# A change to a kernel

A Trainium2 kernel in raw Bass. Each change is traced through the code before it is run; then its result is given, and at the end why.

## The inputs

From the reference program:

~~~python
kernel_name = 'mk_xattn_ffn_d2_seqx_r8_35ece4'
~~~

The reference program's inputs, by name, type and shape:

~~~text
x: float32 [16, 128, 128]
ctx_1024: float32 [16, 120, 128]
L0_xattn_Wq: float32 [128, 128]
L0_xattn_bq: float32 [128]
L0_xattn_Wk: float32 [128, 128]
L0_xattn_bk: float32 [128]
L0_xattn_Wv: float32 [128, 128]
L0_xattn_bv: float32 [128]
L0_xattn_Wo: float32 [128, 128]
L0_xattn_bo: float32 [128]
L0_xattn_w1: float32 [64, 3]
L0_xattn_b1: float32 [64]
L0_xattn_w2: float32 [64, 64]
L0_xattn_b2: float32 [64]
L0_xattn_w3: float32 [1, 64]
L0_xattn_b3: float32 [1]
L0_ffn_norm_scale: float32 [128]
L0_ffn_w_router: float32 [8, 128]
L0_ffn_w_up: float32 [8, 512, 128]
L0_ffn_w_down: float32 [8, 128, 256]
L1_xattn_Wq: float32 [8, 128, 128]
L1_xattn_bq: float32 [8, 128]
L1_xattn_Wk: float32 [8, 128, 128]
L1_xattn_bk: float32 [8, 128]
L1_xattn_Wv: float32 [8, 128, 128]
L1_xattn_bv: float32 [8, 128]
L1_xattn_Wc: float32 [128, 1024]
L1_xattn_bc: float32 [128]
L1_ffn_router_w: float32 [128, 8]
L1_ffn_router_b: float32 [8]
L1_ffn_W1: float32 [8, 128, 64]
L1_ffn_b1: float32 [8, 64]
L1_ffn_W2: float32 [8, 64, 128]
L1_ffn_b2: float32 [8, 128]
~~~

## The kernel

This version passes the check below. Parts that the changes do not touch are left out, as marked.

~~~python
import math
from contextlib import ExitStack
import numpy as np
import concourse.bass as bass
from concourse import mybir
F32 = mybir.dt.float32
F32R = mybir.dt.float32r
BF16 = mybir.dt.bfloat16
U32 = mybir.dt.uint32
ALU = mybir.AluOpType
ACT = mybir.ActivationFunctionType
AX_X = mybir.AxisListType.X
P = 128
NB, LQ, LK, D = 16, 128, 120, 128
H0, DK0 = 16, 8
DH0 = 64
NE = 8
# ... lines 18 to 36 left out
GROUPS = NB // SEQS
class Part:
    def __init__(self, first, seqs, first_tile, first_row):
        self.first, self.seqs, self.of = first, seqs, slice(first, first + seqs)
        self.slots, self.region = 2 * seqs, seqs * LQ
        self.first_tile, self.tiles = first_tile, 2 * seqs + NE - 1
        self.first_row, self.rows = first_row, NE * self.region + (NE - 1) * P
        self.end_tile = first_tile + self.tiles
PART0 = Part(0, 7, 0, 0)
PARTS = (PART0, Part(PART0.seqs, NB - PART0.seqs, PART0.tiles, PART0.rows))
MOST = PARTS[1].seqs
# ... lines 48 to 53 stand in the diff
def part_of(b):
    return int(b >= PARTS[1].first)
def residue(c):
    return 2 * (c % 2) + c // 2
def token_at(p):
    return CLASSES * (p % CLASS) + residue(p // CLASS)
def key_at(slot):
    c, j = divmod(slot, CLASS)
    return CLASSES * j + residue(c) if j < KEYS_OF else LK - 1
def window_mask():
    mask = np.full((P, 4 * P), NEG, np.float64)
    for p in range(P):
        at = 0
        for n, dil in enumerate(DILATIONS):
            count = np.zeros(LK)
            for o in range(K1):
                position = token_at(p) + (o - (K1 - 1) // 2) * dil
                if 0 <= position < LQ:
                    count[min(position, LK - 1)] += 1
            width = (P, P // 2, CLASS, CLASS)[n]
            left = count.copy()
# ... lines 75 to 99 left out
    cols, at, parts = {}, 0, []
# ... lines 101 to 110 left out
def software_pipeline(eng, stages, n=NB, peel=4):
    assert peel == n or all(lag <= peel - 2 for lag, _ in stages) and (n - peel) % 2 == 0
    def step(b, parity):
        for lag, stage in stages:
            if not isinstance(b, int) or 0 <= b - lag < n:
                stage(b - lag, (parity - lag) % 2)
    for b in range(peel):
        step(b, b % 2)
    if n > peel:
        with eng.Fori(0, (n - peel) // 2) as i:
            for parity in range(2):
                step(i * 2 + (peel + parity), parity)
    for b in range(n, n + peel):
        step(b, b % 2)
def reused(eng, sem, b, per=1):
    if not isinstance(b, int) or b >= 2:
        eng.wait_ge(sem, (b - 1) * per)
def build(nc, cols, t, out):
    with ExitStack() as ctx:
# ... lines 130 to 137 left out
        psum = ctx.enter_context(nc.psum_tensor("psum", [P, 8, 512], F32))
        BANK_KEEP, BANK_TAIL = 7, 6
# ... lines 140 to 148 left out
        qT = sb("qT", [P, NB, LQ])
# ... lines 150 to 152 left out
        xT, (x_hi,) = shared("xT", [P, NB, LQ], [("x_hi", [P, NB, LQ], F32R)])
        scored, (x_lo,) = shared("scored", [P, 8 * BH], [("x_lo", [P, NB, LQ], F32R)])
# ... lines 155 to 177 left out
        router1 = sb("router1", [P, NE])
# ... lines 179 to 199 left out
        xnT = sb("xnT", [P, 2, LQ])
        work, (gm, _) = shared("work", [P, 13552], [
            ("gm", [P, 2, SEQS, LQ], F32R), ("work_rest", [P, 13552 - 2 * SEQS * LQ], F32)])
        def area(at, n):
            return work[:, at:at + n]
        W_UP, W_DN, W_L1, W_C = 2048, 6144, 8192, 11264
        upN = area(W_UP, 4096).rearrange("p (t d) -> p t d", d=D)
        dnN = area(W_DN, 2048).rearrange("p (e h) -> p e h", e=NE)
        l1N = area(W_L1, 3072).rearrange("p (w h d) -> p w h d", w=3, h=H1)
        wcN = area(W_C, 1024).rearrange("p (h e) -> p h e", h=H1)
        wcT = area(W_C + 1024, 1024).rearrange("p (h o) -> p h o", h=H1)
# ... lines 211 to 219 left out
        mrow = wa[:, 0:GROUP0 * LQ].bitcast(BF16).rearrange("p (z c) -> p z c", z=2)
        vpad = wa[0:LK, 2048:3328].rearrange("p (z g c) -> p z g c", z=2, g=4)
        opad = sb("opad", [LK, 160])
        qexp = area(0, 1024).rearrange("p (z i q) -> p z i q", z=2, i=GROUP0)
        probT = area(4096, 4096)[0:LK].rearrange("p (z h q) -> p z h q", z=2, h=H0)
        rden = area(2048, 256).rearrange("p (z q) -> p z q", z=2)
        oT = area(2304, 256).rearrange("p (z q) -> p z q", z=2)
        xrow = scored.rearrange("p (b d) -> p b d", b=NB)
        mparts = sb("mparts", [P, 2, 2, LQ], BF16)
        def c_part(at, shape):
            return c_area[:, at:at + shape[0] * shape[1]].rearrange("p (z c) -> p z c", z=shape[0])
        ct_x, ct_xT, ct_silu, ct_h = c_part(0, (RING_C, D)), c_part(512, (2, P)), c_part(768, (2, HID0)), c_part(1280, (2, HID0))
        ct_y = c_part(2304, (RING_C, D))
        ct_w = area(0, 1024).rearrange("p (z c) -> p z c", z=2)
        y_rows = c_part(2816, (2 * RING_C, D)).rearrange("p (r j) d -> p r j d", j=2)
        W_RC = 1024
        rc_width = cols["upto"][1] - cols["tri"][0]
        rconst = area(W_RC, rc_width)
        def rc(name):
            at = cols["tri"][0]
            return rconst[:, cols[name][0] - at:cols[name][1] - at]
        def halves(i, n=P):
            return area(W_RC + rc_width + 64 * i, n // 2).bitcast(BF16)
        tri_b, ones_b = halves(0), halves(1)
        region_all = halves(2, 2 * NB * NE)[0:1]
        region_b = (region_all[:, 0:PARTS[0].slots * NE], region_all[:, PARTS[0].slots * NE:])
        picked_all = halves(4, 2 * NB * NE)
        picked = [picked_all[:, 2 * p.first * NE:2 * (p.first + p.seqs) * NE].rearrange("p (i e) -> p i e", e=NE) for p in PARTS]
        zeros = area(13320, D)
        rows_at = sb("rows_at", [P, 2, 2 * MOST], U32)
# ... lines 250 to 256 stand in the diff
        h1 = wa[:, 0:1024].rearrange("p (z c) -> p z c", z=2)
        yacc = wa[:, 1536:2048].rearrange("p (s d) -> p s d", s=SEQS)
        b2l = wa[:, 3200:3328]
        gates_f = wa[:, 2944:3200].rearrange("p (h c) -> p h c", h=2)
        hg = [of.rearrange("p (m c) -> p m c", m=H1_TILES) for of in (c_area[:, 0:2048], area(1024, 2048))]
        expert_rows = wa[:, 7424:7936].rearrange("p (m c) -> p m c", m=H1_TILES)
        lg = small[:, 1, 0:P].rearrange("p (b e) -> p b e", b=NB)
        mx8 = small[:, 1, P:2 * P].rearrange("p (b e) -> p b e", b=NB)
        ix8 = sb("ix8", [P, NB, 8], U32)
        rt = sb("rt", [P, 6, NB])
        bias_rows = small[:, 3, :].rearrange("p (i d) -> p i d", i=2)
        oh = small[:, 0, :].rearrange("p (j b e) -> p j b e", j=2, b=NB)
        mscratch = nc.dram_tensor("mscratch", (2, NB, H0, LQ), BF16, kind="Internal").ap()
# ... lines 270 to 274 left out
        def banks(a, n, parts=P):
            return psum[0:parts, a:a + n, :]
        keep = psum[:, BANK_KEEP, :]
        logits1 = keep[:, 256:384].rearrange("p (b e) -> p b e", b=NB)
        rank_ps = [keep[:, 512 - p.slots * NE:512] for p in PARTS]
        total_ps = [keep[0:1, 192:192 + p.slots * NE] for p in PARTS]
        in_c = (area(13184, 12).rearrange("p (z s) -> p z s", z=2), area(13196, 4).rearrange("p (z s) -> p z s", z=2),
                area(13200, 8).rearrange("p (z s) -> p z s", z=2),
                c_area[:, 3840:4096].rearrange("p (z d) -> p z d", z=2), None)
        names = ("bn6", "mv", "rstd", "xn", "xnT")
        buffers = {ph: dict(zip(names, in_c if ph == "c" else (bn6, mv, rstd, xn, xnT))) for ph in "bcd"}
# ... lines 286 to 291 stand in the diff
        def class_rows(c):
            return slice(CLASS * c, CLASS * (c + 1))
        def half_rows(e):
            return slice(P // 2 * e, P // 2 * (e + 1))
        heads_at = ((slice(0, 2), 0, P), (slice(2, 4), 2 * P, P // 2), (slice(4, 8), 3 * P, CLASS))
        def by_head(a, z, kind):
            heads, at, width = heads_at[kind]
            n = heads.stop - heads.start
            return a[:, z, at:at + n * width].rearrange("p (h s) -> p h s", h=n)
        def of_head(a, z, h):
            kind = 0 if h < 2 else 1 if h < 4 else 2
# ... lines 303 to 321 left out
        tails = {ph: {n: sem(f"{ph}t_{n}") for n in ("bn", "ag", "pool", "xn", "tp", "ev", *{"b": ("lg", "xr"), "c": (), "d": ("lg", "keep")}[ph])}
                 for ph in "bcd"}
        mrow_zero = sem("mrow_zero")
        r_dve = sem("r_dve")
# ... lines 326 to 335 left out
        d_kps, d_keys_dve, d_keys_act, d_s, d_sm, d_max, d_exp, d_rs, d_a, d_tp, d_aT, d_vwp, d_vw, d_y, d_x = (
            sem("d_" + n) for n in ("kps", "keys_dve", "keys_act", "s", "sm", "max", "exp", "rs", "a", "tp", "aT", "vwp", "vw", "y", "x"))
# ... lines 338 to 358 left out
        def _(sp):
# ... lines 360 to 418 left out
            late = [
                (cst[:, slice(*cols["window"])], t["consts"][:, slice(*cols["window"])]),
                (router1[:, :], t["L1_ffn_router_w"]),
# ... lines 422 to 428 left out
            assert len(late) == N_LATE
            for dst, src in late:
# ... lines 431 to 439 left out
            def load_m(b, z):
                reused(sp, b_s, b)
# ... lines 442 to 445 left out
            software_pipeline(sp, [(0, load_m)])
# ... lines 447 to 500 left out
        def weight_copies(ns, eng, groups):
            for g in groups:
# ... lines 503 to 508 left out
                elif g < UP_GROUPS:
                    ns.mul(dst, src, nscale).then_inc(wt_act, 1)
                else:
                    ns.copy(dst, src).then_inc(wt_act, 1)
        def group_copied(eng, g):
            if g in DVE_GROUPS:
                eng.wait_ge(wt_dve, copied_by_dve(g))
            else:
                eng.wait_ge(wt_act, g + 1 - copied_by_dve(g))
        E_SLOTS = GROUPS * H1_TILES
        EARLY_SLOTS = {NB + 1: (0, 1), NB + 2: (2, 3), NB + 3: (4, 5), NB + 4: (6,)}
# ... lines 520 to 526 stand in the diff
        SCATTERS = {ROUTE_B + 1: range(2), ROUTE_B + 2: range(2, 4), ROUTE_B + 3: range(4, 6), ROUTE_B + 4: range(6, 9),
                    ROUTE_B + 5: range(9, 12), ROUTE_B + 6: range(12, 14)}
        def tile_pipeline(stages, lag=5):
            for n in range(TILES + lag):
                for late, stage in stages:
                    if 0 <= n - late < TILES or late == 0:
                        stage(n - late)
        def c_step(n, late):
            b, odd = divmod(n - C_FIRST - late, 2)
            return b if not odd and 0 <= b < PART0.seqs else None
        def d_step(b, late):
            at = b - 2 - late
            return PART0.seqs + at if 0 <= at < PARTS[1].seqs else None
        @block.scalar
        def _(act):
# ... lines 542 to 557 left out
            def a_project(b, z):
                act.wait_ge(a_qkv, b + 1)
                reused(act, a_s, b, 2)
                reused(act, a_qkeep, b)
                nc.scalar.activation(qs[:, z, :], psum[:, 1, 0:LQ], ACT.Identity, bias=bq0,
                                     accum_out=qsum[:, bass.ds(b, 1)]).then_inc(a_q, 1)
                nc.scalar.activation(kT[:, b, :], psum[:, 1, LQ:LQ + LK], ACT.Identity, bias=bk0,
                                     accum_out=ksum[:, bass.ds(b, 1)]).then_inc(a_k, 1)
            def a_turned(b, z):
                act.wait_ge(a_tps, b + 1)
                reused(act, a_qkv, b)
                reused(act, a_ctx, b)
                nc.scalar.copy(xc[:, z, :], psum[:, 0, 0:LQ + LK]).then_inc(a_xc, 1)
            def a_values(b, z):
                act.wait_ge(a_qkv, b + 1)
                nc.scalar.copy(v0[:, b, :], psum[0:LK, 1, LQ + LK:LQ + LK + D]).then_inc(a_v, 1)
            def a_softmax(half):
                def run(b, z):
                    act.wait_ge(a_neg, b * 2 + half + 1)
                    if half == 0:
                        reused(act, a_bn, b, 2)
# ... lines 579 to 584 left out
            software_pipeline(act, [(1, a_turned), (3, a_softmax(0)), (3, a_softmax(1)), (1, a_project), (1, a_values)],
                              peel=NB)
# ... lines 587 to 599 left out
            def b_softmax(half):
                def run(b, z):
                    act.wait_ge(b_s, b + 1)
                    if half == 0:
                        reused(act, b_od, b)
# ... lines 605 to 609 left out
            def tail_evict(ph):
                of = buffers[ph]
                s = tails[ph]
                def run(b, z):
                    act.wait_ge(s["tp"], b + 1)
                    if ph == "c":
                        if b == 0:
                            act.wait_ge(kept, 1)
                        nc.scalar.activation(xT[:, b, :], turned_at(ph, b), ACT.Identity, bias=ident[:, P - 1:P], scale=eps[:, 2:3]
                                             ).then_inc(s["ev"], 1)
# ... lines 620 to 626 stand in the diff
                        nc.scalar.copy(of["xnT"][:, z, :], turned_at(ph, b)).then_inc(s["ev"], 1)
                return run
            def b_logits(b, z):
                act.wait_ge(tails["b"]["lg"], b + 1)
                nc.scalar.copy(lg[:, b, :], scored_at("b", b)).then_inc(b_lk, 1)
            def b_halves(step):
                if step == NB - 5:
                    act.wait_ge(ld_late, 16 * (N_LATE + 1))
                    nc.scalar.copy(w1_hi[:, :], ew1.rearrange("p n f -> p (n f)")).then_inc(rounded, 1)
                elif step == NB - 4:
                    nc.scalar.copy(rows_r[:, :, :], expert_rows).then_inc(rounded, 1)
                elif step == NB + 1:
                    nc.scalar.activation(nat0[:, 3, 0:1], eps[:, 1:2], ACT.Silu)
            act.wait_ge(wt_dve, copied_by_dve(C_GROUPS - 1))
            software_pipeline(act, [(6, b_logits), (1, b_softmax(0)), (1, b_softmax(1)), (5, tail_evict("b")),
                                    (7, lambda b, z: b_halves(b + 7))], peel=NB)
            staged = {}
            def ct_weights(n):
# ... lines 645 to 648 left out
                nc.scalar.copy(ct_w[:, n % 2, :], upT[:, bass.ds(e * UP_TILES, UP_TILES), :].rearrange("p t c -> p (t c)")
# ... lines 650 to 652 left out
                nc.scalar.activation(ct_silu[:, n % 2, :], psum[:, n % 2, HID0:2 * HID0], ACT.Silu).then_inc(ct_si, 1)
            def ct_result(n):
                act.wait_ge(ct_dn, n + 1)
                if n >= RING_C:
                    act.wait_ge(st_ct[n % RING_C], 16 * (n // RING_C))
                nc.scalar.copy(ct_y[:, n % RING_C, :], psum[:, 4, 0:D]).then_inc(ct_ye, 1)
            def ct_tail(n):
                b = c_step(n, 5)
                if b is not None:
                    tail_evict("c")(b, b % 2)
# ... lines 663 to 670 stand in the diff
                for h in range(H1):
                    e = nc.scalar.activation(of_head(e1, z, h), of_head(s1, z, h), ACT.Exp, bias=d8[:, z, 0, h:h + 1],
                                             accum_out=d8[:, z, 1, h:h + 1])
                e.then_inc(d_exp, 1)
            def e_gelu(v):
                act.wait_ge(e_h, v + 1)
                if v >= 2:
                    act.wait_ge(e_hg, v - 1)
                nc.scalar.activation(h1[:, v % 2, :], psum[:, v % 2, :], ACT.Gelu, bias=b1e[:, v % H1_TILES:v % H1_TILES + 1]
                                     ).then_inc(e_g, 1)
            def e_early(step):
                if step == NB:
                    nc.scalar.activation(small[0:DH0, 6, 0:1], b1c[0:DH0], ACT.Gelu)
                for v in EARLY_GELUS.get(step, ()):
                    e_gelu(v)
            def d_aT_copy(b, z):
                act.wait_ge(d_tp, b + 1)
                reused(act, d_y, b)
                nc.scalar.copy(a1T[:, z], psum[:, 2 + z, :]).then_inc(d_aT, 1)
            def d_ctail(b, z):
                c = d_step(b, TURN_C)
                if c is not None:
# ... lines 693 to 701 left out
            def d_next_keys(b, z):
# ... lines 703 to 706 left out
            software_pipeline(act, [(1, d_vw_copy), (2, d_aT_copy), (TAIL_D, tail_evict("d")), (0, d_ctail), (1, d_softmax),
                                    (0, d_next_keys), (7, lambda b, z: e_early(b + 7))], peel=NB)
# ... lines 709 to 711 left out
        def _(pool):
# ... lines 713 to 733 left out
            def a_keep_context(b, z):
                pool.wait_ge(a_xc, b + 1)
                to = ctxS[:, b, :].rearrange("p (e a j) -> p e a j", e=2, a=2)
                last = xc[:, z, LQ + LK - 1:LQ + LK]
                nc.gpsimd.tensor_copy(to[:, :, :, KEYS_OF:CLASS], last.unsqueeze(2).unsqueeze(3).to_broadcast([P, 2, 2, CLASS - KEYS_OF]))
                nc.gpsimd.tensor_copy(to[:, :, :, 0:KEYS_OF], xc[:, z, LQ:LQ + LK].rearrange("p (j a e) -> p e a j", a=2, e=2)
# ... lines 740 to 748 left out
            def a_expand(b, z):
                pool.wait_ge(a_k, b + 1)
                reused(pool, a_s, b, 2)
# ... lines 752 to 754 left out
            software_pipeline(pool, [(1, a_keep_context), (1, a_expand), (1, a_keep), (3, a_keep_max)], peel=6)
            pool.wait_ge(ld_w, 16 * N_W)
            for c, factor in enumerate((1.0 / (LQ * LK * math.sqrt(DK0)), -1.0 / LQ, 1.0 / LQ)):
# ... lines 758 to 764 left out
            def tail_rstd(ph):
                of = buffers[ph]
                s = tails[ph]
                def run(b, z):
                    pool.wait_ge(s["ag"], b + 1)
                    if ph == "b":
                        reused(pool, s["xr"], b)
# ... lines 772 to 780 left out
                    reused(pool, s["xn"], b)
# ... lines 782 to 785 left out
            def tail_keep(ph):
                of = buffers[ph]
                s = tails[ph]
                def run(b, z):
                    pool.wait_ge(s["ev"], b + 1)
                    nc.gpsimd.tensor_copy(x_hi[:, b, :], of["xnT"][:, z, :]).then_inc(x_rounded[ph], 1)
                    pool.wait_ge(x_rounded[ph], b + 1)
                    nc.gpsimd.tensor_tensor(x_lo[:, b, :], of["xnT"][:, z, :], x_hi[:, b, :].bitcast(F32), ALU.subtract
                                            ).then_inc(s["keep"], 1)
                return run
            def b_stage(b, z):
                reused(pool, b_od, b)
# ... lines 798 to 803 left out
            nc.gpsimd.memset(wa[:, 0:GROUP0 * LQ], 0.0).then_inc(mrow_zero, 1)
# ... lines 805 to 807 left out
            def scatter(h, i):
# ... lines 809 to 811 left out
                b = PARTS[h].first + i % PARTS[h].seqs
                nc.gpsimd.indirect_dma_start(by_expert[:, :], bass.IndirectOffsetOnAxis(rows_at[:, h, i:i + 1], 0),
                                             xrow[:, b, :], None).then_inc(scattered[h], 16)
            def weight_exp(h):
# ... lines 816 to 818 left out
                nc.gpsimd.tensor_tensor(ew_t[:, 0, of], euler[:, 0:PARTS[h].seqs], rt[:, 0, of], ALU.pow).then_inc(k_exp, 1)
# ... lines 820 to 822 left out
            software_pipeline(pool, [(0, b_stage), (3, tail_rstd("b")), (3, b_scatter)], peel=NB)
# ... lines 824 to 846 left out
            def gather(b):
                h, r = part_of(b), b % RING_C
                if b == PARTS[h].first:
                    for s in range(RING_C):
                        pool.wait_ge(st_ct[s], 16 * len(range(s, PARTS[h].end_tile, RING_C)))
                if b >= RING_C:
                    pool.wait_ge(c_added, b - RING_C + 1)
                for j in range(2):
                    i = j * PARTS[h].seqs + b - PARTS[h].first
                    nc.gpsimd.indirect_dma_start(y_rows[:, r, j, :], None, by_expert[:, :],
# ... lines 857 to 862 stand in the diff
                    b = PARTS[h].first + at - 1 - h
                    tail_rstd("c")(b, b % 2)
            for k in range(PARTS[0].seqs + 1):
                c_gather(k, 0)
                c_tail(k, 0)
            def d_add_bias(b, z):
                if b == 0:
                    pool.wait_ge(l1_dve, L1_DONE)
                pool.wait_ge(tails["c"]["xn"], b + 1)
                nc.gpsimd.tensor_tensor(x[:, b, :], x[:, b, :], bias_rows[:, 0, :], ALU.add).then_inc(d_xb, 1)
            def gate_exp(half):
                of = slice(ROUTED * half, ROUTED * (half + 1))
                pool.wait_ge(k_diff, len(PARTS) + half + 1)
                nc.gpsimd.tensor_tensor(rt[:, 1, of], euler[:, 0:ROUTED], rt[:, 0, of], ALU.pow).then_inc(k_exp, 1)
            software_pipeline(pool, [(0, lambda b, z: c_gather(b, 1)), (0, lambda b, z: c_tail(b, 1)),
                                     (0, d_add_bias), (NORM_D, tail_rstd("d")), (TAIL_D, tail_keep("d")), (0, e_biases),
                                     (7, lambda b, z: gate_exp(0) if b + 7 == NB - 2 else None)], peel=NB)
            gate_exp(1)
        @block.vector
        def _(dve):
# ... lines 883 to 911 left out
            def a_norm(b, z):
                reused(dve, a_tps, b)
# ... lines 914 to 920 left out
            def a_rowmax(half):
                def run(b, z):
                    dve.wait_ge(a_s, b * 2 + half + 1)
                    if half == 0:
                        reused(dve, a_exp, b, 2)
                        reused(dve, a_nkeep, b)
# ... lines 927 to 941 left out
            software_pipeline(dve, [(0, a_norm), (3, a_rowmax(0)), (4, a_stats(1)), (3, a_rowmax(1)), (3, a_stats(0))], peel=NB)
# ... lines 943 to 985 left out
            def b_expand(b, z):
                reused(dve, b_s, b)
                nc.vector.scalar_tensor_tensor(out=qexp[:, z], in0=qT[:, b, :].unsqueeze(1).to_broadcast([P, GROUP0, LQ]),
                                               scalar=invtT[:, bass.ds(b, 1)],
                                               in1=groupmask.unsqueeze(2).to_broadcast([P, GROUP0, LQ]),
                                               op0=ALU.mult, op1=ALU.mult).then_inc(b_qexp, 1)
            def b_recip(b, z):
                dve.wait_ge(b_od, b + 1)
                reused(dve, b_oT, b)
                nc.vector.reciprocal(rden[:, z, :], psum[:, 4, LQ:2 * LQ]).then_inc(b_rden, 1)
            def b_norm(b, z):
                dve.wait_ge(b_rden, b + 1)
                reused(dve, b_y, b)
                nc.vector.tensor_tensor(oT[:, z, :], psum[:, 4, 0:LQ], rden[:, z, :], ALU.mult).then_inc(b_oT, 1)
# ... lines 1000 to 1007 left out
            def tail_stats(ph, ready):
                of = buffers[ph]
                s, stats_wait = tails[ph], carrier()
                def run(b, z, count=None):
                    stats_wait(b, (ready, b + 1 if count is None else count), (s["ag"], b - 1))
                    nc.vector.bn_stats(of["bn6"][:, z, :], x[:, b, :]).then_inc(s["bn"], 1)
                return run
            def tail_aggr(ph):
                of = buffers[ph]
                s, stats_wait, pool_per = tails[ph], carrier(), 3 if ph == "b" else 2
                def run(b, z):
                    stats_wait(b, (s["bn"], b + 1), (s["pool"], (b - 1) * pool_per), (s["xr" if ph == "b" else "xn"], b - 1))
                    nc.vector.bn_aggr(of["mv"][:, z, :], of["bn6"][:, z, :]).then_inc(s["ag"], 1)
                return run
            def tail_norm(ph):
                of = buffers[ph]
                s, pool_per, at = tails[ph], *((3, 0) if ph == "b" else (2, 1))
                def run(b, z):
                    dve.wait_ge(s["pool"], (b + 1) * pool_per)
                    if ph == "b":
                        reused(dve, b_x, b)
                    else:
                        reused(dve, s["tp"], b)
                    nc.vector.tensor_scalar(of["xn"][:, z, :], x[:, b, :], of["mv"][:, z, 0:1], of["rstd"][:, z, at:at + 1],
                                            ALU.subtract, ALU.mult).then_inc(s["xn"], 1)
                return run
            def tail_rms(b, z):
                s = tails["b"]
# ... lines 1036 to 1049 left out
            def highest_logits(first, stop):
                dve.wait_ge(b_lk, stop)
                for b in range(first, stop):
                    i = nc.vector.max(mx8[:, b, :], lg[:, b, :])
                k_done(i)
                k_after()
                for b in range(first, stop):
                    i = nc.vector.max_index(ix8[:, b, :], mx8[:, b, :], lg[:, b, :])
                k_done(i)
            def pick_experts(h):
                of, seqs = PARTS[h].of, PARTS[h].seqs
# ... lines 1061 to 1065 left out
                nc.vector.tensor_tensor(picked[h].rearrange("p (j b) e -> p j b e", j=2),
                                        iota.unsqueeze(1).unsqueeze(1).to_broadcast([P, 2, seqs, NE]),
                                        rt[:, 4:6, of].unsqueeze(3).to_broadcast([P, 2, seqs, NE]), ALU.is_equal
# ... lines 1069 to 1079 left out
            def tile_table(h, piece):
# ... lines 1081 to 1087 left out
                filled, sums = square(152, NE, p.seqs), square(232, NE, NE)
                past, before = square(296, tiles, NE), square(512, tiles, NE)
                if piece == 0:
                    k_done(nc.vector.tensor_reduce(number, total_ps[h].rearrange("p (i e) -> p e i", e=NE), AX_X, ALU.add))
                    k_after()
                    k_done(nc.vector.tensor_tensor(filled, number.unsqueeze(2).to_broadcast([1, NE, p.seqs]),
                                                   rc("tile_ends")[0:1, 0:p.seqs].unsqueeze(1).to_broadcast([1, NE, p.seqs]),
# ... lines 1095 to 1141 left out
            def b_table(step):
                for piece in PIECES_AT.get(step, ()):
                    tile_table(0, piece)
                if step == NB + 3:
                    highest_logits(PARTS[1].of.start, NB - 1)
            software_pipeline(dve, [(0, b_expand), (3, b_residual), (3, tail_stats("b", b_x1)), (4, tail_norm("b")),
                                    (4, tail_rms), (2, b_add_bias), (2, b_recip),
                                    (3, tail_aggr("b")), (2, b_norm), (0, b_route),
                                    (7, lambda b, z: b_table(b + 7))], peel=NB)
            pick_experts(1)
            r_done, r_after = counted(r_dve)
# ... lines 1153 to 1158 stand in the diff
                r_after()
                for b in range(of.start, of.stop):
                    i = nc.vector.max(mx8[:, b, :], lg[:, b, :])
                r_done(i)
            def route_experts(half):
                of = slice(ROUTED * half, ROUTED * (half + 1))
                r_after()
                nc.vector.tensor_tensor(rt[:, 0, of], mx8[:, of, 1], mx8[:, of, 0], ALU.subtract).then_inc(k_diff, 1)
                for b in range(of.start, of.stop):
                    i = nc.vector.max_index(ix8[:, b, :], mx8[:, b, :], lg[:, b, :])
# ... lines 1169 to 1172 left out
                for j in range(2):
                    r_done(nc.vector.tensor_tensor(oh[:, j, of], iota.unsqueeze(1).to_broadcast([P, ROUTED, NE]),
                                                   rt[:, 4 + j, of].unsqueeze(2).to_broadcast([P, ROUTED, NE]), ALU.is_equal))
            def route_weights(half):
                of = slice(ROUTED * half, ROUTED * (half + 1))
# ... lines 1178 to 1184 left out
                for j in range(2):
                    r_done(nc.vector.tensor_tensor(oh[:, j, of], oh[:, j, of],
                                                   rt[:, 3 - j, of].unsqueeze(2).to_broadcast([P, ROUTED, NE]), ALU.mult))
# ... lines 1188 to 1201 left out
            def e_mask(g):
# ... lines 1203 to 1205 left out
                nc.vector.tensor_tensor(gm[:, at], gT[:, half, :].bitcast(F32).unsqueeze(1).to_broadcast([P, SEQS, LQ]),
                                        own[:, at, :].unsqueeze(2).to_broadcast([P, SEQS, LQ]), ALU.mult).then_inc(e_gm, 1)
# ... lines 1208 to 1225 left out
                                        ).then_inc(ct_hm, 1)
            def c_combine(b, z):
                if b == PARTS[part_of(b)].first:
                    expert_weights(part_of(b))
                dve.wait_ge(ld_y[b % RING_C], 32 * (b // RING_C + 1))
                dve.wait_ge(b_x, b + 1)
                k_done(nc.vector.scalar_tensor_tensor(out=x[:, b, :], in0=y_rows[:, b % RING_C, 0, :],
                                                      scalar=ew_t[:, 2, b:b + 1], in1=x[:, b, :],
                                                      op0=ALU.mult, op1=ALU.add))
                k_after()
# ... lines 1236 to 1247 stand in the diff
                    if b is not None:
                        for stage in stages:
                            stage(b, b % 2)
            tile_pipeline([(0, lambda n: ct_turned(n) if n < TILES else None), (1, ct_product), (0, ct_route),
                           (0, c_parts)])
            def d_keys(p, half):
                dve.wait_ge(d_kps, 2 * p + half + 1)
                if p >= 2:
                    dve.wait_ge(d_s, 2 * p - 2)
                of = slice(4 * half, 4 * half + 2)
# ... lines 1258 to 1260 left out
            def d_next_keys(b, z):
                if b // 2 + 1 < NB // 2:
                    d_keys(b // 2 + 1, b % 2)
            def d_scores(b, z):
                dve.wait_ge(d_s, b + 1)
                reused(dve, d_exp, b)
# ... lines 1267 to 1271 left out
            def d_weights(b, z):
# ... lines 1273 to 1275 left out
                reused(dve, d_tp, b)
# ... lines 1277 to 1281 left out
            def d_residual(b, z):
                dve.wait_ge(d_y, b + 1)
                dve.wait_ge(d_xb, b + 1)
                nc.vector.tensor_tensor(x[:, b, :], psum[:, BANK_TAIL, 128:128 + D], x[:, b, :], ALU.add
                                        ).then_inc(d_x, 1)
# ... lines 1287 to 1298 left out
            def e_early(step):
                if step == NB - 3:
                    route_experts(0)
                if step == NB:
                    gates_by_row(0)
                    e_mask(0)
                    e_mask(1)
                for v in EARLY_SLOTS.get(step, ()):
                    e_gated(v)
            def e_route(step):
                if step == ROUTED + LOGITS_D:
                    route_logits(0)
                if step == NB - 1:
                    route_weights(0)
# ... lines 1313 to 1320 stand in the diff
            route_weights(1)
            for pair in range(2):
                e_residual(0, pair)
            gates_by_row(1)
            e_mask(2)
            e_residual(1, 0)
            e_mask(3)
            e_residual(1, 1)
            for v in range(8, E_SLOTS):
                e_gated(v)
                if v == E_SLOTS - 3:
# ... lines 1332 to 1336 left out
        def _(pe):
# ... lines 1338 to 1343 left out
            def a_turn(b, z):
# ... lines 1345 to 1350 left out
                turn(psum[:, 0, 0:LQ], xn[:, z, :], P)
                turn(psum[:, 0, LQ:LQ + LK], craw[:, b % RING_X, :], LK).then_inc(a_tps, 1)
            def a_project(b, z):
# ... lines 1354 to 1357 left out
                nc.tensor.matmul(psum[:, 1, 0:LQ], w4T[:, 0, :], xc[:, z, 0:LQ], start=True, stop=True)
                nc.tensor.matmul(psum[:, 1, LQ:LQ + LK], w4T[:, 1, :], xc[:, z, LQ:LQ + LK], start=True, stop=True)
                nc.tensor.matmul(psum[0:LK, 1, LQ + LK:LQ + LK + D], xc[:, z, LQ:LQ + LK], w4T[:, 2, :], start=True, stop=True
# ... lines 1361 to 1374 left out
            software_pipeline(pe, [(3, a_scores(0)), (1, a_turn), (3, a_scores(1)), (1, a_project)], peel=NB)
# ... lines 1376 to 1421 left out
            def attention_biases(step):
                dst = psum[:, 5, 384:384 + D]
                if step == NB + 2:
# ... lines 1425 to 1427 left out
                heads = {NB + 2: range(3), NB + 3: range(3, H1)}.get(step, ())
# ... lines 1429 to 1431 left out
                if step == NB + 3:
                    m.then_inc(l1_pe, 1)
            def tail_turn(ph):
                of = buffers[ph]
                s = tails[ph]
                def run(b, z):
                    pe.wait_ge(s["xr" if ph == "b" else "xn"], b + 1)
                    if b:
                        pe.wait_ge(s["ev"], b)
                        if ph == "b":
                            pe.wait_ge(b_lk, b)
                    if ph == "c":
                        if b == 0:
# ... lines 1445 to 1451 stand in the diff
                of = buffers[ph]
                s = tails[ph]
                def run(b, z):
                    pe.wait_ge(s["ev"], b + 1)
                    if ph == "b":
                        if b:
# ... lines 1458 to 1465 stand in the diff
            def b_scores(b, z):
                pe.wait_ge(b_qexp, b + 1)
                if not isinstance(b, int) or b >= 1:
                    pe.wait_ge(b_exp, b * 2)
                for g in range(H0 // GROUP0):
                    rows = slice(GROUP_ROWS * g, GROUP_ROWS * (g + 1))
                    nc.tensor.matmul(psum[0:LK, g, :], kT[rows, b, :],
                                     qexp[rows, z].rearrange("p i q -> p (i q)"), start=True, stop=False)
                pe.wait_ge(ld_m[z], (b - z + 2) * 32)
                for g in range(H0 // GROUP0):
# ... lines 1476 to 1478 left out
            def b_output(b, z):
# ... lines 1480 to 1483 left out
                for c, pad in ((0, None), (1, opad)):
                    for i in range(4):
                        for g in range(4):
                            w = vpad[:, z, g, 32 * i:32 * i + 32] if pad is None else pad[:, 32 * i:32 * i + 32]
                            m = nc.tensor.matmul(psum[32 * g:32 * g + 32, 4, c * LQ:(c + 1) * LQ], w,
# ... lines 1489 to 1514 left out
            software_pipeline(pe, [(6, tail_logits("b", routerT)), (0, b_rank), (1, b_scores), (5, tail_turn("b")),
                                   (3, b_project), (2, b_output), (7, lambda b, z: attention_biases(b + 7))], peel=NB)
# ... lines 1517 to 1541 left out
            c_turn = tail_turn("c")
            def c_part(stage, b):
                if b is not None:
                    stage(b, b % 2)
# ... lines 1546 to 1548 left out
            tile_pipeline([(0, lambda n: ct_turn(n) if n < TILES else None), (1, ct_up_project), (0, ct_route), (2, ct_down_project),
                           (0, lambda n: c_part(c_turn, c_step(n, 4)))])
# ... lines 1551 to 1558 left out
            def d_next_keys(b, z):
                if b // 2 + 1 < NB // 2:
                    d_keys(b // 2 + 1, b % 2)
            def d_values_whole(b, z):
                if b:
                    pe.wait_ge(d_vw, b)
# ... lines 1565 to 1576 left out
            def d_scores_whole(b, z):
                pe.wait_ge(tails["c"]["ev"], b + 1)
# ... lines 1579 to 1587 left out
                        m = nc.tensor.matmul(psum[class_rows(c), 2 + z, at:at + P], xT[:, b, class_rows(c)], of[:, heads, slots(c)],
                                             start=True, stop=True)
                m.then_inc(d_s, 1)
            def d_turn(b, z):
                pe.wait_ge(d_a, b + 1)
                for i in range(4):
                    m = turn(psum[:, 2 + z, i * P:(i + 1) * P], a1[:, z, i * P:(i + 1) * P], P)
                m.then_inc(d_tp, 1)
            d_sum = psum[:, BANK_TAIL, 128:128 + D]
            def d_output_whole(b, z):
                pe.wait_ge(d_aT, b + 1)
# ... lines 1599 to 1613 stand in the diff
                if v == 0:
                    pe.wait_ge(d_keys_dve, NB)
                    pe.wait_ge(d_keys_act, NB)
                if m == 0:
                    pe.wait_ge(tails["d"]["keep"], (g + 1) * SEQS)
                if v >= 2:
                    pe.wait_ge(e_g, v - 1)
                for i, (w, xs) in enumerate(((w1_hi, x_hi), (w1_hi, x_lo), (w1_lo, x_hi))):
                    mm = nc.tensor.matmul(psum[:, m % 2, :], w[:, m * P:(m + 1) * P],
                                          xs[:, g * SEQS:(g + 1) * SEQS, :].rearrange("p b q -> p (b q)"),
                                          start=(i == 0), stop=(i == 2))
                mm.then_inc(e_h, 1)
            def turn_gates(half):
                pe.wait_ge(e_split, half + 1)
                if half == 0:
                    pe.wait_ge(d_vw, NB)
# ... lines 1630 to 1639 left out
            def e_output(g, pair):
# ... lines 1641 to 1653 left out
                for i, sq in enumerate(range(2 * pair, 2 * pair + 2)):
                    for m in range(H1_TILES):
                        mm = nc.tensor.matmul(both_seqs[:, i * D:(i + 1) * D], hg[g % 2][:, m, sq * LQ:(sq + 1) * LQ], ew2[:, m, :],
# ... lines 1657 to 1670 left out
            def e_early(step):
                if step == NB - 2:
                    for v in range(2):
                        e_hidden(v)
                if step == NB:
                    turn_gates(0)
                for v in EARLY_SLOTS.get(step, ()):
                    e_slot(v)
            pe.wait_ge(halved, 1)
            pe.wait_ge(ld_late, 16 * (N_LATE + 1))
# ... lines 1681 to 1690 stand in the diff
            for pair in range(2):
                e_output(GROUPS - 1, pair)
_INS = ['x', 'ctx_1024', 'L0_xattn_Wq', 'L0_xattn_bq', 'L0_xattn_Wk', 'L0_xattn_bk', 'L0_xattn_Wv', 'L0_xattn_bv',
        'L0_xattn_Wo', 'L0_xattn_bo', 'L0_xattn_w1', 'L0_xattn_b1', 'L0_xattn_w2', 'L0_xattn_b2', 'L0_xattn_w3',
        'L0_xattn_b3', 'L0_ffn_norm_scale', 'L0_ffn_w_router', 'L0_ffn_w_up', 'L0_ffn_w_down', 'L1_xattn_Wq',
        'L1_xattn_bq', 'L1_xattn_Wk', 'L1_xattn_bk', 'L1_xattn_Wv', 'L1_xattn_bv', 'L1_xattn_Wc', 'L1_xattn_bc',
        'L1_ffn_router_w', 'L1_ffn_router_b', 'L1_ffn_W1', 'L1_ffn_b1', 'L1_ffn_W2', 'L1_ffn_b2']
def kernel(**inputs):
    import numpy as _np
    import concourse.bacc as _bacc
# ... lines 1701 to 1709 left out
    out = nc.dram_tensor("out_0_dram", (NB, LQ, D), F32, kind="ExternalOutput").ap()
# ... lines 1711 to 1713 left out
~~~

## The check

Each version is built for the chip and then run in the instruction-level simulator with its race detector on. The run must end, and the outputs must be finite and agree with the reference within bounds. A version can fail by a data race, a semaphore race, a deadlock, NaN or inf, wrong values, a read of memory that it has not written, or a refusal by the build. The simulator fills memory that was never written with NaN and refuses most reads of bytes that still belong to an earlier tile.

## Change 1, to the kernel above

~~~diff
--- before.py
+++ after.py
@@ -48,6 +48,7 @@
 TILES, ROWS = PARTS[1].end_tile, PART0.rows + PARTS[1].rows
 CLEAR_ROWS = -(-ROWS // (P * (NB - 4))) * P
 RING_C = 4
+RING_V = 3
 RING_X = 4
 BOUNDED = ("an expert is the smaller of NE - 1 and a sum of ones; a tile's first row lies in its expert's region, which "
            "holds every tile that the same table counts")
@@ -250,7 +251,7 @@
         tile_tab = sb("tile_tab", [1, 2, 2, -(-PARTS[1].tiles // 4) * 4], U32)
         ew_t = sb("ew_t", [P, 4, NB])
         euler = sb("euler", [P, MOST])
-        vw = area(0, 2048).rearrange("p (z c) -> p z c", z=2)
+        vw = area(0, 1024 * RING_V).rearrange("p (z c) -> p z c", z=RING_V)
         keys = area(3072, 4096).rearrange("p (z h b s) -> p z h b s", z=2, h=H1, b=2)
         s1, e1, a1, a1T = (area(7168 + 1024 * i, 1024).rearrange("p (z c) -> p z c", z=2) for i in range(4))
         d8 = sb("d8", [P, 2, 3, H1])
@@ -286,6 +287,8 @@
         def gates_at(half):
             return psum[:, BANK_TAIL if half else 4, 0:P]
         def turned_at(ph, b):
+            if ph == "d":
+                return keep[:, LQ:2 * LQ]
             return psum[:, BANK_KEEP if ph == "c" and part_of(b) else BANK_TAIL, 0:LQ]
         def scored_at(ph, b):
             return logits1[:, b, :] if ph == "d" else psum[:, BANK_TAIL, LQ:LQ + NE]
@@ -520,7 +523,7 @@
         EARLY_GELUS = {NB: (0, 1), NB + 1: (2, 3), NB + 2: (4, 5), NB + 3: (6, 7), NB + 4: (8,)}
         ROUTED = NB // 2
         BIASES0, L1_SUMS, L1_DONE = 1, 2, 3
-        TURN_C, NORM_D, TAIL_D, LOGITS_D = 2, 3, 4, 5
+        TURN_C, TURN_D, NORM_D, TAIL_D, LOGITS_D = 2, 2, 3, 4, 5
         ROUTE_B, C_FIRST = PART0.seqs + 5, PART0.tiles + 7
         TABLE_PIECES = 5
         PIECES_AT = {NB - 1: (0,), NB: (1, 2), NB + 1: (3,), NB + 2: (4,)}
@@ -620,7 +623,11 @@
                         return
                     if ph == "d":
                         reused(act, s["keep"], b)
-                    reused(act, s["lg"], b)
+                        if b:
+                            act.wait_ge(s["lg"], b)
+                        act.wait_ge(tails["c"]["tp"], min(NB, PART0.seqs + b + TAIL_D - 1 - TURN_C))
+                    else:
+                        reused(act, s["lg"], b)
                     if ph == "b":
                         nc.scalar.mul(of["xnT"][:, z, :], turned_at(ph, b), nscale).then_inc(s["ev"], 1)
                     else:
@@ -663,8 +670,9 @@
             tile_pipeline([(0, lambda n: ct_weights(n) if n < TILES else None), (1, ct_gate), (2, ct_result), (0, ct_tail)])
             def d_vw_copy(b, z):
                 act.wait_ge(d_vwp, b + 1)
-                reused(act, d_y, b)
-                nc.scalar.copy(vw[:, z], psum[:, 4:6, :].rearrange("p a c -> p (a c)")).then_inc(d_vw, 1)
+                if b >= RING_V:
+                    act.wait_ge(d_y, b - RING_V + 1)
+                nc.scalar.copy(vw[:, (b + 1) % RING_V], psum[:, 4:6, :].rearrange("p a c -> p (a c)")).then_inc(d_vw, 1)
             def d_softmax(b, z):
                 act.wait_ge(d_max, b + 1)
                 reused(act, d_a, b)
@@ -857,6 +865,8 @@
                                                  bass.IndirectOffsetOnAxis(rows_at[:, h, i:i + 1], 0)).then_inc(ld_y[r], 16)
             def c_gather(at, h):
                 if at in range(PARTS[h].seqs):
+                    if h and at >= TURN_D + 1:
+                        pool.wait_ge(d_y, at - TURN_D)
                     gather(PARTS[h].first + at)
             def c_tail(at, h):
                 if at - 1 - h in range(PARTS[h].seqs):
@@ -1153,6 +1163,7 @@
             def route_logits(half):
                 of = slice(ROUTED * half, ROUTED * (half + 1))
                 dve.wait_ge(tails["d"]["lg"], of.stop)
+                dve.wait_ge(tails["d"]["ev"], min(NB, of.stop + LOGITS_D - TAIL_D))
                 dve.wait_ge(tails["c"]["ev"], min(NB, PARTS[0].seqs + of.stop + LOGITS_D - 1 - TURN_C - 1))
                 r_done(nc.vector.tensor_tensor(lg[:, of, :], logits1[:, of, :],
                                                rb1.unsqueeze(1).to_broadcast([P, ROUTED, NE]), ALU.add))
@@ -1236,12 +1247,15 @@
                 nc.vector.scalar_tensor_tensor(out=x[:, b, :], in0=y_rows[:, b % RING_C, 1, :], scalar=ew_t[:, 3, b:b + 1],
                                                in1=x[:, b, :], op0=ALU.mult, op1=ALU.add).then_inc(c_added, 1)
             c_stats, c_aggr, c_norm = tail_stats("c", c_added), tail_aggr("c"), tail_norm("c")
-            def c_tail(seq_at, norm_late):
-                for late, stages in ((norm_late, (c_norm,)), (0, (c_combine, c_stats, c_aggr))):
-                    b = seq_at(late)
-                    if b is not None:
-                        for stage in stages:
-                            stage(b, b % 2)
+            def d_combine(step, z):
+                b = d_step(step, 0)
+                if b is not None:
+                    for stage in (c_combine, c_stats, c_aggr):
+                        stage(b, b % 2)
+            def d_cnorm(step, z):
+                b = d_step(step, 1)
+                if b is not None:
+                    c_norm(b, b % 2)
             def c_parts(n):
                 for late, stages in ((0, (c_combine,)), (1, (c_stats, c_aggr)), (3, (c_norm,))):
                     b = c_step(n, late)
@@ -1313,8 +1327,8 @@
             for half in range(2):
                 d_keys(0, half)
             software_pipeline(dve, [(0, lambda b, z: e_route(b)), (1, d_scores), (NORM_D, d_residual), (NORM_D, tail_stats("d", d_x)),
-                                    (NORM_D, tail_aggr("d")), (0, lambda b, z: c_tail(lambda late: d_step(b, late), 1)), (0, d_next_keys),
-                                    (NORM_D, tail_norm("d")), (1, d_weights), (7, lambda b, z: e_early(b + 7))], peel=NB)
+                                    (NORM_D, tail_aggr("d")), (0, d_combine), (0, d_next_keys),
+                                    (NORM_D, tail_norm("d")), (0, d_cnorm), (1, d_weights), (7, lambda b, z: e_early(b + 7))], peel=NB)
             route_logits(1)
             e_gated(7)
             route_experts(1)
@@ -1445,7 +1459,9 @@
                             pe.wait_ge(l1_dve, L1_DONE)
                         pe.wait_ge(b_lk, NB)
                     if ph == "d":
-                        pe.wait_ge(d_x, min(b + TAIL_D - 2, NB))
+                        pe.wait_ge(tails["c"]["ev"], min(NB, PART0.seqs + b + TAIL_D - 2 - TURN_C))
+                        if b == ROUTED + 1:
+                            pe.wait_ge(r_dve, 1)
                     turn(turned_at(ph, b), xrow[:, b, :] if ph == "b" else of["xn"][:, z, :], P).then_inc(s["tp"], 1)
                 return run
             def tail_logits(ph, weights):
@@ -1458,8 +1474,6 @@
                             pe.wait_ge(b_lk, b)
                     else:
                         pe.wait_ge(tails["c"]["ev"], min(NB, PART0.seqs + b + LOGITS_D - 2 - TURN_C))
-                        if b == ROUTED:
-                            pe.wait_ge(r_dve, 1)
                     nc.tensor.matmul(scored_at(ph, b), of["xnT"][:, z, :], weights, start=True, stop=True
                                      ).then_inc(s["lg"], 1)
                 return run
@@ -1599,15 +1613,13 @@
                 pe.wait_ge(d_vw, b + 1)
                 if b:
                     pe.wait_ge(d_x, b)
-                if b >= TAIL_D - 2:
-                    pe.wait_ge(tails["d"]["ev"], b - TAIL_D + 3)
                 for h in range(2):
-                    nc.tensor.matmul(d_sum, a1T[:, z, h * P:(h + 1) * P], vw[:, z, h * D:(h + 1) * D], start=(h == 0), stop=False)
+                    nc.tensor.matmul(d_sum, a1T[:, z, h * P:(h + 1) * P], vw[:, (b + 1) % RING_V, h * D:(h + 1) * D], start=(h == 0), stop=False)
             def d_output_tiles(b, z):
                 for at, of in ((2 * P, lambda c: 2 + c // 2), (3 * P, lambda c: 4 + c)):
                     for c in range(CLASSES):
                         m = nc.tensor.matmul(d_sum[class_rows(c)], a1T[:, z, at:at + P][:, class_rows(c)],
-                                             vw[:, z, of(c) * D:(of(c) + 1) * D], start=False, stop=(at == 3 * P))
+                                             vw[:, (b + 1) % RING_V, of(c) * D:(of(c) + 1) * D], start=False, stop=(at == 3 * P))
                 m.then_inc(d_y, 1)
             def e_hidden(v):
                 g, m = divmod(v, H1_TILES)
@@ -1681,10 +1693,10 @@
             pe.wait_ge(ct_ye, TILES)
             for half in range(2):
                 d_keys(0, half)
-            software_pipeline(pe, [(2, d_turn), (TAIL_D, tail_turn("d")), (LOGITS_D, tail_logits("d", router1)),
-                                   (0, lambda b, z: c_part(c_turn, d_step(b, TURN_C))), (0, d_next_keys), (2, d_output_whole),
+            software_pipeline(pe, [(TURN_D, d_turn), (TAIL_D, tail_turn("d")), (LOGITS_D, tail_logits("d", router1)),
+                                   (0, lambda b, z: c_part(c_turn, d_step(b, TURN_C))), (0, d_next_keys), (TURN_D, d_output_whole),
                                    (0, d_values_whole), (0, d_scores_whole), (0, d_scores_tiles), (0, d_values_tiles),
-                                   (2, d_output_tiles), (7, lambda b, z: e_early(b + 7))], peel=NB)
+                                   (TURN_D, d_output_tiles), (7, lambda b, z: e_early(b + 7))], peel=NB)
             for v in range(7, E_SLOTS):
                 e_slot(v)
             e_output(2, 1)
~~~

### Trace

1. The diff, hunk by hunk.
 - `RING_V = 3`: new constant.
 - `vw`: `area(0, 2048)` with 2 slots becomes `area(0, 3072)` with 3 slots of 1024 columns.
 - `turned_at("d")`: bank 6 columns 0:128 becomes bank 7 (`keep`) columns 128:256.
 - `TURN_D = 2`: new name.
 - ACT `tail_evict`: for "d", waits on `lg` and on the c `tp`.
 - `d_vw_copy`: three-slot index and a new `d_y` wait.
 - Pool `c_gather`: new `d_y` wait.
 - `route_logits`: new wait on d `ev`.
 - DVE `c_tail` becomes `d_combine` and `d_cnorm`; the norm moves later in the step.
 - PE `tail_turn`: `d_x` wait becomes c `ev`, and an `r_dve` wait moves in from `tail_logits`.
 - `d_output_whole`: the d `ev` wait goes; `vw` index changes. PE list: 2 becomes `TURN_D`.

2. Space for `vw`. Slots cover columns 0:1024, 1024:2048 and 2048:3072; `keys` starts at 3072, so they meet without overlap. Column 2048 on was used by `rden`, `oT` and early `upN` (finished phases), perhaps by the tail of `rconst`/`halves`, and later by `hg[1]` = `area(1024, 2048)`, columns 1024:3072. Could `iota`, read late by `route_experts(1)`, live there? No: `e_gated(4..7)` fills all of `hg[1]` before that call, in the old version too. The routing constants used by DVE for part 1 end with its `tile_pipeline`. Slot 2 is first written by `d_vw_copy(1)`, after `d_values(1)`, which PE issues after `d_scores(0)`; that needs keys DVE makes after the pipeline (its exact wait is left out).

3. Ring order. Slot of b is (b+1)%3: b=0 slot 1, b=1 slot 2, b=2 slot 0, b=3 slot 1. `d_vw_copy(3)` waits `d_y >= 1`, which is `d_output(0)`, slot 1's last reader. Middle, b=8, slot 0: waits `d_y >= 6`, `d_output(5)`, slot 0. Last, b=15: slot 1, waits 13, `d_output(12)`, slot 1. Both PE readers use the same index after `d_vw >= b+1`.

4. Does phase e overwrite a live slot? b=14 is in slot 0, b=15 in slot 1, b=13 in slot 2. `gm` covers columns 0:1024 (SEQS 4 times LQ 128, twice), written by `e_mask` at DVE step 16. It follows `gates_by_row(0)`, which needs `turn_gates(0)`, issued by PE at step 16 after `d_output_tiles(14)`. The Trainium skill's TensorE page says matmuls complete in program order, so slot 0 is finished. `e_gated(4)` writes column 1024 on at step 19; `d_residual(15)` at step 18 waited `d_y >= 16`. The +1 in the index preserves these endings.

5. Bank 7 columns. c turns of part 1 use 0:128, d turns 128:256, logits 256:384. `rank_ps` and `total_ps` belong to finished routing. Columns are disjoint, but the PSUM page says two engines on one bank and quadrant collide even at different columns, so every pair needs order.

6. PE order at step s: d turn b=s-4, logits s-5, c turn s+3 (steps 4 to 12). ACT order: d evict s-4, then c evict s+3.
 - Before the d turn: c `ev >= min(16, 7+b)`. At s=4: 7, at s=8: 11, all c turns issued before. At s=13: 16. d `ev >= b` covers the previous d evict.
 - Logits come next on PE. Can ACT evict d(b) run beside them? It waits `lg >= b`, meaning logits(b-1), issued just after turn b.
 - Can the c turn run beside evict d(b)? Evict waits c `tp >= min(16, 8+b)`: 8 at b=0, c turn 7 of the same step; 16 at b=8, the last. So all three PE writes precede it.
 - The c evict of that step is awaited by the next step's d turn. At s=20 only logits(15) remains, behind d `ev >= 16`.

7. DVE reads bank 7 in `route_logits(0)` at step 13. It waits `lg >= 8`, d `ev >= min(16, 8+5-4)` = 9, c `ev >= min(16, 7+8+5-1-2-1)` = 16. PE's last bank-7 writes in step 12 are d turn 8, logits 7 and c turn 15; all are covered, with ACT's reads. The next PE write is d turn 9 at step 13: `b == ROUTED + 1` is 9, so it waits `r_dve >= 1`, the read's own increment. The old test at logits 8 would have come too late; the moved one comes first. `route_logits(1)` waits d `ev` 16.

8. Bank 6 after the removed waits. It holds `d_sum` at 128:256; the DVE read is ordered by `d_x >= b` before `d_output(b)`. Part-0 c evictions read bank 6 on ACT before `d_vw_copy(0)`, and `d_output(0)` waits `d_vw >= 1`. So neither the removed d `ev` nor `d_x` in `tail_turn` guards anything left. No foreign `start=True` falls within the open `d_sum` group. `gates_at(1)` follows `route_weights(1)`, after all DVE residuals.

9. DVE reordering. Step s now runs `d_combine` b=s+5 before `d_cnorm` b=s+4. `mv` and `bn6` have two slots: aggr(s+5) writes the slot of s+3, whose norm ran at step s-1, guarded by c `xn >= b-1`. The norm of s+4 reads the other slot. `d_add_bias` still waits c `xn >= b+1`. The c turn at PE step s needs the norm from DVE step s-1, so the move inside a step breaks nothing.

10. Deadlock by Pool's new wait? At `at`=s it wants `d_y >= s-2`, `d_output(s-3)`, PE step s-1. at=3: `d_y >= 1`, PE step 2, which needs no d norm. at=8: `d_y >= 6`, PE step 7; that needs d norm 3 (Pool rstd at step 6), c norm 10 (Pool step 5, gather at step 3), residual 4 at DVE step 7 (bias 4, Pool step 4). All are earlier Pool steps. DVE step 7's prior combine, b=11, uses the gather of step 4. No return edge to Pool step 8.

11. Deadlock by ACT's new waits? Evict d(b) waits c turn b+7, which needs c `ev >= b+7`, an eviction of ACT's previous step, and c norm from DVE's previous step. At step 13, d turn 9 waits for DVE's first action of step 13, which needs only PE, ACT step 12 results. `d_aT` and `d_vw` precede evict on ACT and depend on PE work not behind it. No cycle.

12. The names: `TURN_D` stands in the shared scope, `RING_V` at module level; DVE's old `c_tail` has no other printed caller, Pool has its own. Operands keep their engines; all loops have peel=NB, so `if b` sees integers.

13. The riskiest new access is ACT's read of bank 7 beside logits and c turns; the `lg` and c `tp` waits close it, and `r_dve` at b=9 closes DVE's read. The remaining doubt is unseen use of columns 2048:3072 or unseen bank use in phase e. The forecast is a pass.

Verdict before the run: it passes the check (chance of passing: 83 in 100).

### Result

The version passed the check. It also gave the right result on a Trainium2 chip.

## Why change 1 passed

A near version read memory that it had not written, or went out of bounds:

~~~text
RuntimeError: Attempt to read data for sbuf tensor work (id: 61) accessed memory that's potentially conflicting with
  - gm (line 132, 
~~~

From that version to this one:

~~~diff
--- before.py
+++ after.py
@@ -673,5 +673,5 @@
                 if b >= RING_V:
                     act.wait_ge(d_y, b - RING_V + 1)
-                nc.scalar.copy(vw[:, b % RING_V], psum[:, 4:6, :].rearrange("p a c -> p (a c)")).then_inc(d_vw, 1)
+                nc.scalar.copy(vw[:, (b + 1) % RING_V], psum[:, 4:6, :].rearrange("p a c -> p (a c)")).then_inc(d_vw, 1)
             def d_softmax(b, z):
                 act.wait_ge(d_max, b + 1)
@@ -1615,10 +1615,10 @@
                     pe.wait_ge(d_x, b)
                 for h in range(2):
-                    nc.tensor.matmul(d_sum, a1T[:, z, h * P:(h + 1) * P], vw[:, b % RING_V, h * D:(h + 1) * D], start=(h == 0), stop=False)
+                    nc.tensor.matmul(d_sum, a1T[:, z, h * P:(h + 1) * P], vw[:, (b + 1) % RING_V, h * D:(h + 1) * D], start=(h == 0), stop=False)
             def d_output_tiles(b, z):
                 for at, of in ((2 * P, lambda c: 2 + c // 2), (3 * P, lambda c: 4 + c)):
                     for c in range(CLASSES):
                         m = nc.tensor.matmul(d_sum[class_rows(c)], a1T[:, z, at:at + P][:, class_rows(c)],
-                                             vw[:, b % RING_V, of(c) * D:(of(c) + 1) * D], start=False, stop=(at == 3 * P))
+                                             vw[:, (b + 1) % RING_V, of(c) * D:(of(c) + 1) * D], start=False, stop=(at == 3 * P))
                 m.then_inc(d_y, 1)
             def e_hidden(v):
~~~

The easiest place to break was the end of the ring, where phase e reuses the columns under `vw`. `gm` takes the first 2 * 4 * 128 = 1024 columns of `work`, exactly `vw` slot 0. DVE fills its first half in `e_mask(0)` and its second in `e_mask(1)` at step 16, while PE reads `vw` for b=15 only at step 17.

With `(b + 1) % RING_V`, b=15 uses slot 1 (columns 1024:2048) and b=14 uses slot 0. PE issues `d_output_tiles(14)` before `turn_gates(0)` in step 16, so slot 0 is finished before the gates feed the masks. Slot 1 becomes `hg[1]` only at `e_gated(4)`, step 19, after `d_residual(15)` has waited `d_y >= 16`.

The near version used `b % RING_V`: 15 % 3 = 0, so the last values sat under `gm`. `turn_gates(0)` waits `d_vw >= 16`, which orders the copy but not PE's later read. The message names a read of `work` conflicting with `gm`; the reader is likely the `d_output` matmuls for b=15. The deciding rule, from the code and the message, is that a slot's last reader must precede the tile that takes its bytes. The old two-slot index also gave slot 1 to b=15.

The trace in hindsight. The forecast was right. Step 4 decided it: it placed b=14 in slot 0, b=15 in slot 1 and `gm` over slot 0, and noted that "The +1 in the index preserves these endings". Step 12 is too wide in one clause: it says that all loops have peel=NB, but `software_pipeline(sp, [(0, load_m)])` takes the default peel of 4 and a Pool loop of phase a has `peel=6`. For this change only the loops that run the changed stages matter; the printed phase d loops have `peel=NB`, so `if b` does see integers there. Step 4 relied on the left-out wait in `gates_by_row`, step 2 on PE's left-out wait for DVE's keys, and step 7 on the left-out body of `counted` for the `r_dve` count. The pass settles, for the check, the doubt in step 13 about other uses of columns 2048:3072 and of the banks.

To carry over. When a ring over shared memory changes its depth, work out which slot the last trips land in and check each slot's last reader against the first write by the next phase's tile at those columns.
